# A change to a kernel

A Trainium2 kernel in raw Bass. Each change is traced through the code before it is run; then its result is given, and at the end why.

## The inputs

From the reference program:

~~~python
kernel_name = 'mk_flamingo_gated_d1_seqx_r4_5b9086'
~~~

The reference program's inputs, by name, type and shape:

~~~text
x: float32 [4, 512, 256]
ctx_1024: float32 [4, 512, 256]
g_xattn: float32 [1]
g_ffn: float32 [1]
L0_xattn_Wq: float32 [256, 256]
L0_xattn_bq: float32 [256]
L0_xattn_Wk: float32 [256, 256]
L0_xattn_bk: float32 [256]
L0_xattn_Wv: float32 [256, 256]
L0_xattn_bv: float32 [256]
L0_xattn_Wo: float32 [256, 256]
L0_xattn_bo: float32 [256]
L0_ffn_q_node_w: float32 [15, 256]
L0_ffn_q_node_b: float32 [15]
L0_ffn_q_w1: float32 [16, 256, 64]
L0_ffn_q_b1: float32 [16, 64]
L0_ffn_q_w2: float32 [16, 64, 256]
L0_ffn_q_b2: float32 [16, 256]
L0_ffn_k_node_w: float32 [15, 256]
L0_ffn_k_node_b: float32 [15]
L0_ffn_k_w1: float32 [16, 256, 64]
L0_ffn_k_b1: float32 [16, 64]
L0_ffn_k_w2: float32 [16, 64, 256]
L0_ffn_k_b2: float32 [16, 256]
L0_ffn_v_node_w: float32 [15, 256]
L0_ffn_v_node_b: float32 [15]
L0_ffn_v_w1: float32 [16, 256, 64]
L0_ffn_v_b1: float32 [16, 64]
L0_ffn_v_w2: float32 [16, 64, 256]
L0_ffn_v_b2: float32 [16, 256]
~~~

## The kernel

This version passes the check below. Parts that the changes do not touch are left out, as marked.

~~~python
import concourse.bass as bass
from concourse import mybir
from contextlib import ExitStack
F32 = mybir.dt.float32
BF16 = mybir.dt.bfloat16
I32 = mybir.dt.int32
ALU = mybir.AluOpType
ACT = mybir.ActivationFunctionType
AX = mybir.AxisListType
P = 128
B, S, D = 4, 512, 256
H, HD = 16, 16
TB = S // P
T = B * TB
KT = D // P
HG = 4
NG = H // HG
STRIP = 32
VW = HD + 1
VROW = H * VW + STRIP - VW
LEAVES, HID, DEPTH = 16, 64, 4
NODES = LEAVES - 1
SETS = 3
SLOTS = T + LEAVES - 1
NT = SETS * SLOTS
PAIRS = (SLOTS + 1) // 2
NP = SETS * PAIRS
EARLY = T - TB
GXSR = 3
ZERO_ROWS = SLOTS * P // 32
GXR = 4
YSR = 4
PR_RING = 4
PT_LAG, OUT_LAG = 3, 4
FIRST_Y = [42, 46]
Y_LAG = 3
EPS = 1e-5
MASKED = -1e30
LOWEST = -3.0e38
Q_PARTS = [0, 0, 0, 1, 1, 2]
K_PARTS = [0, 1, 2, 0, 1, 0]
ROWS = HD * len(Q_PARTS)
ROWS_MAX = ROWS + 3
WIDTH = [S - P * j for j in range(TB)]
START = [sum(WIDTH[:j]) for j in range(TB)]
SEEN = sum(WIDTH)
MAX_UNITS = [(0, [0, 1, 2, 3]), (1, [0, 1]), (1, [2, 3])] + [(i, [h]) for i in (2, 3) for h in range(HG)]
EXP_UNITS = [(j, [h]) for j in (0, 1) for h in range(HG)] + [(2, [0, 1]), (2, [2, 3]), (3, [0, 1, 2, 3])]
NU = len(MAX_UNITS)
assert NU == len(EXP_UNITS)
MAX_BANKS, EXP_BANKS = 2, 3
PV_LAG = 3
LOAD_LEAD = 3
WARM = {0: 10, 1: 6}
LEAD = 20
LN_STEPS = 14
ROUTE_STEPS = 9
NORM_AT = 16
CT_AT, XT_AT, Q_AT, K_AT = 17, 19, 22, 24
V_AT, AOT_AT, O_AT = 7, 11, 13
LN_AT, X2T_AT, NODE_AT = [None, 27, 16, 16], [None, None, 30, 28], [None, None, 34, 31]
RANK_AT = 37
X2T_LATE, NODE_LATE = 0, 2
X2T_STEP = 5
LN_PER_UNIT = 2
MINUS_AT = [13 - LEAD + 11 * n for n in range(1, 5)]
def build(nc, x, ctxt, g_x, g_f, wq, bq, wk, bk, wv, bv, wo, bo, trees, out):
# ... lines 68 to 70 left out
    parts_dram = nc.dram_tensor("parts_dram", (B, 2, 3, D, S), BF16, kind="Internal").ap()
    xs_dram = [nc.dram_tensor(f"xs_dram{s}", (SLOTS * P, D), F32, kind="Internal").ap() for s in range(SETS)]
    ys_dram = [nc.dram_tensor(f"ys_dram{s}", (SLOTS * P, D), F32, kind="Internal").ap() for s in range(SETS)]
    stack = ExitStack()
    with stack:
        def sb(name, shape, dt=F32):
            return stack.enter_context(nc.sbuf_tensor(name, shape, dt))
        def pb(name, shape, dt=F32):
            return stack.enter_context(nc.psum_tensor(name, shape, dt))
        def sem(name):
            return stack.enter_context(nc.semaphore(name))
        X = sb("X", [P, T, D])
        XS = sb("XS", [P, T, D])
        XT = sb("XT", [P, KT, S])
        CT = sb("CT", [P, KT, S])
        WQT = sb("WQT", [P, KT, D])
        WKT = sb("WKT", [P, KT, D])
        WVT = sb("WVT", [P, KT, D])
        WOT = sb("WOT", [P, KT, D])
        NODET = sb("NODET", [P, KT, SETS * NODES])
        B1T = sb("B1T", [2 * HID, SETS * LEAVES])
        Q32 = sb("Q32", [P, 4, S])
        PARTS = sb("PARTS", [P, 4, 3, S], BF16)
        QK = sb("QK", [P, 2, 2, H * S], BF16)
        VA = sb("VA", [P, 2, TB, VROW])
        PT = sb("PT", [P, 2, HG, SEEN])
        AT = sb("AT", [P, NG, S])
        OT = sb("OT", [P, 2, S])
# ... lines 99 to 122 left out
        MX = sb("MX", [P, 2, NG, TB, HG])
        MR = sb("MR", [P, 2, TB, HG])
        MP = sb("MP", [P, 2, TB, 3, HG], BF16)
        MT = sb("MT", [3 * HG, 2, S], BF16)
        SC = sb("SC", [P, T, SETS * NODES])
        POSI = sb("POSI", [P, T * SETS], I32)
        LEAFI = MX[:, :, :, :, :].rearrange("p n g t h -> p (n g t h)").bitcast(I32)[:, 0:NT]
        CX = [XS[:, TB * (B - 1):TB * B, :]] * (B - 1) + [Q32[:, 0:2, :].rearrange("p c (t d) -> p (c t) d", d=D)]
        pt0 = PT[:, 0, :, :].rearrange("p h s -> p (h s)")
        pt1 = PT[:, 1, :, :].rearrange("p h s -> p (h s)")
        RAW = [pt0[:, KT * D * n:KT * D * (n + 1)].rearrange("p (a d) -> p a d", a=KT) for n in range(4)]
        RAWN = pt1[0:SETS * NODES, 0:D]
        RAWB1 = pt1[0:SETS * LEAVES, D:D + 2 * HID]
        AOT = AT[:, 0:KT, :]
        AO = AT[:, KT:2 * KT, :].rearrange("p c (t d) -> p (c t) d", d=D)
        W1 = QK[:, 0, :, :].rearrange("p a n -> p (a n)").bitcast(F32)[:, 0:SETS * LEAVES * 2 * HID]
        W2 = [QK[:, 1, 0, :].bitcast(F32), QK[:, 1, 1, :].bitcast(F32), pt0[:, 0:LEAVES * D]]
        used = [0]
        def carve(region, cols, dt=F32):
            words = cols * (2 if dt == BF16 else 4) // 4
            used[0] += words
            part = region[:, used[0] - words:used[0]]
            return part if dt == F32 else part.bitcast(dt)
        vaf = VA[:, :, :, :].rearrange("p a t c -> p (a t c)")
        atf = AT[:, :, :].rearrange("p g s -> p (g s)")
        def va(n, t):
            return VA[:, n, t, 0:H * VW].rearrange("p (h c) -> p h c", c=VW)
        TS = T * SETS
        q32f = Q32[:, :, :].rearrange("p c s -> p (c s)")
        GO = carve(q32f, TS * NODES, BF16).rearrange("p (n k) -> p n k", k=NODES)
        LV = [carve(q32f, TS * 2 ** d, BF16).rearrange("p (n k) -> p n k", k=2 ** d) for d in (1, 2, 3, 4)]
        CUM = carve(q32f, TS * LEAVES, BF16)
        RKA = carve(q32f, EARLY * SETS * LEAVES)
        assert used[0] <= q32f.shape[1]
        used[0] = 0
        RKB = carve(atf, TB * SETS * LEAVES)
        OVER = carve(atf, TB * SETS * LEAVES)
        LEQ = carve(atf, SETS * SLOTS * 2 * LEAVES, BF16)
        LEAFF = carve(atf, SETS * SLOTS)
        assert used[0] <= atf.shape[1] and SLOTS % 2
        used[0] = 0
        GX = Q32[:, :, :].rearrange("p c s -> p (c s)").rearrange("p (n k d) -> p n k d", n=GXR, k=2)
        GXS = carve(pt1, GXSR * 2 * D).rearrange("p (n k a c) -> p n k a c", n=GXSR, k=2, a=2)
        W1S = carve(pt1, 2 * 2 * 2 * HID).rearrange("p (n k d) -> p n k d", n=2, k=2)
        HT = carve(pt1, 2 * 2 * P).rearrange("p (n k d) -> p n k d", n=2, k=2)
# ... lines 168 to 171 left out
        COUNT = carve(partsf, SETS * LEAVES, I32)
        PAGES = carve(partsf, SETS * LEAVES)
        MORE = carve(partsf, SETS * LEAVES)
        FIRST = carve(partsf, SETS * LEAVES)
        ROOM = carve(partsf, SETS * LEAVES)
        BACK = carve(partsf, SETS * LEAVES)
        STEP = carve(partsf, SETS * LEAVES)
        ENDS = carve(partsf, SETS * 2 * LEAVES)
        POSF = carve(partsf, TS)
        YS = carve(partsf, YSR * 2 * D).rearrange("p (n k d) -> p n k d", n=YSR, k=2)
        assert used[0] <= partsf.shape[1]
        YQ = [region[:, 0:T // 2 * D].rearrange("p (t d) -> p t d", d=D) for region in (vaf, atf)]
        YV = QK[:, 1, 0, :].bitcast(F32).rearrange("p (t d) -> p t d", t=T)
        def y_rows(s, t):
            return (YQ[t // (T // 2)][:, t % (T // 2), :], XS[:, t, :], YV[:, t, :])[s]
        YT = QK[:, 1, 1, :].bitcast(F32).rearrange("p (n s k c) -> p n s k c", n=2, s=2, k=KT)
        PR = Q32[:, :, :]
        PRT = QK[:, 0, 0, 0:4 * S].bitcast(F32).rearrange("p (n s) -> p n s", n=2)
# ... lines 190 to 198 left out
        def ps_y(i):
            return ps_a if i % 2 == 0 else ps_d
        def ps_xt(u):
            return ps_pv[:, :] if u % 2 == 0 else ps_exp[:, 2, :]
        def ps_prt(n):
            return ps_pv[:, :] if n % 2 == 0 else ps_exp[:, 2, :]
# ... lines 205 to 216 left out
        a_full, a_free = sem("a_full"), sem("a_free")
        d_full, d_free = sem("d_full"), sem("d_free")
# ... lines 219 to 229 left out
        exp_full, exp_free = sem("exp_full"), sem("exp_free")
# ... lines 231 to 233 left out
        xs_out = [sem(f"xs_out{s}") for s in range(SETS)]
# ... lines 235 to 237 left out
        w2_in = [sem(f"w2_in{n}") for n in range(SETS)]
        sel_ready, rank_full, pos_ready, leaf_ready = (
            sem(n) for n in ("sel_ready", "rank_full", "pos_ready", "leaf_ready"))
# ... lines 241 to 248 left out
        def front(b, names):
            return [(bank, (name, b, m)) for name in names for m, bank in enumerate("dd" if name == "v" else "ad")]
        def back(b):
            return [("a", ("aot", b, 0)), ("d", ("aot", b, 1)), ("a", ("o", b, 0)), ("d", ("o", b, 1))]
        def scores(b):
            return [("a", ("x2t", b, 0)), ("d", ("x2t", b, 1)), ("d", ("n", b, 0))]
# ... lines 255 to 279 left out
        turn = {}
# ... lines 281 to 287 left out
        def parts_done(b, c=3):
            return 2 * b + c // 2 + 1
        def claim(pe, what):
            if turn[what]:
                pe.wait_ge(emptied[bank_of[what]], turn[what])
            return scratch[bank_of[what]]
        def slots(p):
            first = SLOTS * (p // PAIRS) + 2 * (p % PAIRS)
            return [first] if p % PAIRS == PAIRS - 1 else [first, first + 1]
        def rows(p):
            first = 2 * P * (p % PAIRS)
            return slice(first, first + P * len(slots(p)))
        block = stack.enter_context(nc.Block())
        @block.sync
        def _(sp):
# ... lines 303 to 315 left out
            def bounce_out(b):
                for c in range(4):
                    sp.wait_ge(parts_dve if c % 2 else parts_ready, parts_done(b, c))
                    sp.dma_start(parts_dram[b, c // 2, :, P * (c % 2):P * (c % 2 + 1), :].rearrange("n p s -> p n s"),
                                 PARTS[:, c, :, :]).then_inc(parts_out[c // 2] if b else first_out[c % 2], 16)
            def first_bounce_in():
                for m in range(2):
                    sp.wait_ge(first_out[m], 32)
                    for s, used in enumerate((Q_PARTS, K_PARTS)):
                        for g, n in enumerate(used):
                            sp.dma_start(QK[g:ROWS:len(used), 0, s, H // 2 * S * m:H // 2 * S * (m + 1)].rearrange(
                                "p (h s) -> p h s", h=H // 2),
                                parts_dram[0, s, n, P * m:P * (m + 1), :].rearrange("(h p) s -> p h s", p=HD)
                                ).then_inc(first_in[m], 16)
            def bounce_in(b):
                if b >= 2:
                    sp.wait_ge(exp_full, NU * NG * (b - 1))
                for s, used in enumerate((Q_PARTS, K_PARTS)):
                    sp.wait_ge(parts_out[s], 32 * b)
                    for g, n in enumerate(used):
                        sp.dma_start(QK[g:ROWS:len(used), b % 2, s, :].rearrange("p (h s) -> p h s", h=H),
                                     parts_dram[b, s, n].rearrange("(h p) s -> p h s", p=HD)).then_inc(qk_in[b % 2], 16)
            def load_ctx(b):
                sp.wait_ge(a_full, turn["ct", b - 1, 0] + 1)
                sp.wait_ge(d_full, turn["ct", b - 1, 1] + 1)
                if b == B - 1:
                    sp.wait_ge(parts_ready, parts_done(b - 1))
                    sp.wait_ge(parts_dve, parts_done(b - 1))
                sp.dma_start(CX[b], cr[b]).then_inc(c_in[b], 16)
            def fill_rows(s):
                if s == 0:
                    sp.wait_ge(zero_ready, 1)
                each = ZERO_ROWS * D // P
                flat = xs_dram[s].rearrange("r d -> (r d)").rearrange("(p n e) -> p n e", p=P, e=each)
                n = SLOTS * P // ZERO_ROWS // 4
                for k in range(4):
                    sp.wait_ge(exp_full, NU * NG * s + 6 * k + 2)
                    sp.dma_start(flat[:, n * k:n * (k + 1), :],
                                 zeros[:, :].unsqueeze(1).to_broadcast([P, n, each])).then_inc(xs_zero[s], 16)
# ... lines 355 to 359 left out
            bounce_in(1)
            fill_rows(0)
            for b in range(B):
                if b + 2 < B:
                    bounce_out(b + 2)
                if b + 3 < B:
                    load_ctx(b + 3)
                if b + 2 < B:
                    bounce_in(b + 2)
                    fill_rows(b + 1)
                if b == B - 2:
                    sp.wait_ge(exp_full, NU * NG * (B - 1))
                    for s in range(SETS):
                        sp.dma_start(W1[:, LEAVES * 2 * HID * s:LEAVES * 2 * HID * (s + 1)].rearrange("p (l n) -> p l n", l=LEAVES),
                                     trees[s][2].rearrange("l (p j) h -> p l (j h)", j=2)).then_inc(w1_in, 16)
            for s in range(SETS):
                if s == 0:
                    sp.wait_ge(exp_full, NU * NG * B)
                if s == 2:
                    sp.wait_ge(pv_done, TB * NG * B)
                sp.dma_start(W2[s][0:HID, :].rearrange("p (l d) -> p l d", l=LEAVES),
                             trees[s][4].rearrange("l h d -> h l d")).then_inc(w2_in[s], 16)
                sp.dma_start(W2[s][HID + 1:P, :].rearrange("p (l d) -> p l d", l=LEAVES),
                             trees[s][4][:, 1:HID, :].rearrange("l h d -> h l d")).then_inc(w2_in[s], 16)
                sp.dma_start(W2[s][HID:HID + 1, :], trees[s][5].rearrange("(a l) d -> a (l d)", a=1)).then_inc(w2_in[s], 16)
            def load_rows(u):
                k = len(slots(u))
                if u == 0:
                    sp.wait_ge(pos_ready, 3)
                if u % PAIRS == 0:
                    sp.wait_ge(xs_out[u // PAIRS], 16 * T)
                if u >= GXR:
                    sp.wait_ge(xt_full, u - GXR + 1)
                sp.dma_start(GX[:, u % GXR, 0:k, :],
                             xs_dram[u // PAIRS][rows(u), :].rearrange("(k p) d -> p k d", p=P)
                             ).then_inc(gx_in[u % GXR], 16)
            for u in range(LOAD_LEAD):
                load_rows(u)
            for i in range(NP + GXR + 1):
                if i + LOAD_LEAD < NP:
                    load_rows(i + LOAD_LEAD)
                r = i - GXR - 1
                if r >= 0:
                    n = len(slots(r))
                    sp.wait_ge(y_free, r + 1)
                    sp.dma_start(ys_dram[r // PAIRS][rows(r), :].rearrange("(k p) d -> p k d", p=P),
                                 YS[:, r % YSR, 0:n, :]).then_inc(y_out[r % YSR], 16)
            for n in range(T):
                sp.wait_ge(out_ready, n + 1)
                sp.dma_start(outr[n // TB, :, n % TB, :], X[:, n, :]).then_inc(out_done, 16)
            sp.wait_ge(out_done, 16 * T)
        @block.gpsimd
        def _(pool):
            links = 0
            def link(ins):
                nonlocal links
                links += 1
                ins.then_inc(chain_pool, 1)
                pool.wait_ge(chain_pool, links)
            made = 0
            def const(ins):
                nonlocal made
                made += 1
                ins.then_inc(consts, 1)
                pool.wait_ge(consts, made)
            link(nc.gpsimd.memset(ident[:, :], 0.0))
            link(nc.gpsimd.affine_select(out=ident[:, :], in_=ident[:, :], compare_op=ALU.not_equal, fill=1.0,
# ... lines 427 to 444 left out
            def small(dst, src):
                pool.dma_start(dst, src).then_inc(small_in, 16)
            small(gates[:, 0:1], g_x.to_broadcast([P, 1]))
            small(gates[:, 1:2], g_f.to_broadcast([P, 1]))
            small(bvb[:, :], bv.rearrange("(a d) -> a d", a=1).to_broadcast([P, D]))
            for s in range(SETS):
                small(nbb[:, NODES * s:NODES * (s + 1)],
                      trees[s][1].rearrange("(a d) -> a d", a=1).to_broadcast([P, NODES]))
                pool.dma_start(RAWN[NODES * s:NODES * (s + 1), :], trees[s][0]).then_inc(node_in, 16)
                for k in range(2):
                    pool.dma_start(RAWB1[LEAVES * s:LEAVES * (s + 1), HID * k:HID * (k + 1)],
                                   trees[s][3]).then_inc(node_in, 16)
            small(bob[:, :], bo.rearrange("(a d) -> a d", a=1).to_broadcast([P, D]))
            def split(b):
                for c in (0, 2):
                    bank, what = ("a", "d")[c % 2], (("q", "k")[c // 2], b, c % 2)
                    pool.wait_ge(emptied[bank], turn[what] + 1)
                    link(nc.gpsimd.tensor_tensor(Q32[:, c, :], Q32[:, c, :], PARTS[:, c, 0, :], ALU.subtract))
                    link(nc.gpsimd.tensor_copy(PARTS[:, c, 1, :], Q32[:, c, :]))
                    nc.gpsimd.tensor_tensor(PARTS[:, c, 2, :], Q32[:, c, :], PARTS[:, c, 1, :],
                                            ALU.subtract).then_inc(parts_ready, 1)
                    pool.wait_ge(parts_ready, parts_done(b, c))
            split(0)
            split(1)
            nc.gpsimd.memset(zeros[:, :], 0.0).then_inc(zero_ready, 1)
            pool.wait_ge(small_in, 16 * SMALLS)
            pool.wait_ge(tanh_done, 1)
            nc.gpsimd.tensor_scalar(bob[:, :], bob[:, :], tg[:, 0:1], None, ALU.mult).then_inc(bob_ready, 1)
            pool.wait_ge(bob_ready, 1)
            for b in range(B):
                pool.wait_ge(xn_ready, XN1_TURN(b))
                xb = X[:, TB * b:TB * (b + 1), :]
                nc.gpsimd.tensor_tensor(xb, xb, bob[:, :].unsqueeze(1).to_broadcast([P, TB, D]), ALU.add).then_inc(xb_ready, 1)
                if b + 2 < B:
                    split(b + 2)
            def scatter(s, t):
                c = t * SETS + s
                if t == 0:
                    pool.wait_ge(xs_zero[s], 64)
                nc.gpsimd.indirect_dma_start(
                    out=xs_dram[s][:, :], out_offset=bass.IndirectOffsetOnAxis(ap=POSI[:, c:c + 1], axis=0),
                    in_=XS[:, t, :], in_offset=None).then_inc(xs_out[s], 16)
            pool.wait_ge(xn_ready, XN2_TURN(B - 2))
            pool.wait_ge(pos_ready, 1)
            for t in range(EARLY):
                scatter(0, t)
            pool.wait_ge(xn_ready, XN2_TURN(B - 1))
            pool.wait_ge(pos_ready, 2)
            for t in range(EARLY, T):
                scatter(0, t)
            pool.wait_ge(pos_ready, 3)
            for s in range(1, SETS):
                for t in range(T):
                    ahead = t // 2 - 2 if s == 1 else 10 + 3 * t // 4
                    if ahead > 0:
                        pool.wait_ge(h_full, ahead)
                    scatter(s, t)
            def stored(s):
                for n in range(YSR):
                    pool.wait_ge(y_out[n], 16 * len(range(n, PAIRS * (s + 1), YSR)))
            def gather_y(s, t):
                c = t * SETS + s
                nc.gpsimd.indirect_dma_start(
                    out=y_rows(s, t), out_offset=None, in_=ys_dram[s][:, :],
                    in_offset=bass.IndirectOffsetOnAxis(ap=POSI[:, c:c + 1], axis=0)).then_inc(u_in[s][t // TB], 16)
            pool.wait_ge(leaf_ready, 1)
            for s in range(2):
                stored(s)
                for t in range(T if s == 0 else 2 * TB):
                    pool.wait_ge(y_full, PAIRS * (s + 1) + 4 + t)
                    gather_y(s, t)
            stored(2)
            later = [(2, 0), (1, 2), (2, 1), (1, 3), (2, 2), (2, 3)]
            for m, (s, t) in enumerate((s, TB * b + t) for s, b in later for t in range(TB)):
                pool.wait_ge(s_full, 1 + m // 2)
                gather_y(s, t)
        @block.scalar
        def _(act):
# ... lines 523 to 525 left out
            def evac(what, dst, src, func=ACT.Copy, **kw):
                act.wait_ge(a_full, turn[what] + 1)
                nc.scalar.activation(dst, src, func, **kw).then_inc(a_free, 1)
            def evac_d(what, dst, src):
                act.wait_ge(d_full, turn[what] + 1)
                nc.scalar.activation(dst, src, ACT.Copy).then_inc(d_free, 1)
            wide = [ps[:, :].rearrange("p (a s) -> p a s", a=KT) for ps in (ps_a, ps_d)]
            def evac_parts(what, c, s):
                act.wait_ge(a_full, turn[what] + 1)
                nc.scalar.activation(Q32[:, c, :], ps_a[:, :], ACT.Identity, bias=bias[:, s, 0:1])
                nc.scalar.activation(PARTS[:, c, 0, :], ps_a[:, :], ACT.Identity, bias=bias[:, s, 0:1]
                                     ).then_inc(a_free, 1)
            def evac_xt(b):
                if b:
                    act.wait_ge(d_full, turn["k", b - 1, 1] + 1)
                evac(("xt", b, 0), XT[:, 0, :], ps_a[:, :])
            def evac_ct(b):
                if b:
                    act.wait_ge(d_full, turn["v", b - 1, 1] + 1)
                evac(("ct", b, 0), CT[:, 0, :], ps_a[:, :])
            def evac_q(b):
                if b == 0:
                    act.wait_ge(bias_done, 1)
                else:
                    act.wait_ge(parts_ready, parts_done(b - 1))
                    for n in range(2):
                        act.wait_ge(parts_out[n] if b > 1 else first_out[n], 32 * max(1, b - 1))
                evac_parts(("q", b, 0), 0, 0)
            def evac_k(b):
                evac_parts(("k", b, 0), 2, 1)
            def evac_minus_max(grp):
                if grp >= 2:
                    act.wait_ge(mt_in[grp % 2], 48 * (grp // 2))
                evac(("m", grp), MT[:, grp % 2, :], ps_a[0:3 * HG, 0:S // 2].bitcast(BF16))
            def load_minus_max(grp):
                b, hg = divmod(grp, NG)
                act.wait_ge(a_free, turn["m", grp] + 1)
                for n in range(3):
                    act.dma_start(QK[ROWS + n:ROWS + n + 1, b % 2, 0, HG * S * hg:HG * S * (hg + 1)].rearrange(
                        "p (h s) -> p h s", h=HG), MT[HG * n:HG * (n + 1), grp % 2, :]).then_inc(mt_in[grp % 2], 16)
            def evac_pv(b, hg):
                grp = NG * b + hg
                act.wait_ge(pv_done, TB * (grp + 1))
                if grp >= 2:
                    act.wait_ge(d_full, turn["t", (grp - 2) // NG, (grp - 2) % NG] + 1)
                nc.scalar.activation(OT[:, grp % 2, :], ps_pv[:, :], ACT.Copy).then_inc(ot_ready, 1)
            def evac_aot(b):
                if b:
                    act.wait_ge(d_full, turn["o", b - 1, 1] + 1)
                evac(("aot", b, 0), AOT[:, 0, :], ps_a[:, :])
# ... lines 576 to 592 left out
            for b in range(B):
                for hg in range(NG):
# ... lines 595 to 597 left out
                    for u, (j, heads) in enumerate(EXP_UNITS):
                        k = NU * grp + u
                        act.wait_ge(exp_full, k + 1)
                        w = WIDTH[j]
                        nc.scalar.activation(
# ... lines 603 to 630 left out
            evac(("x2t", B - 1, 0), XT[:, 0, :], ps_a[:, :])
            act.wait_ge(leaf_ready, 1)
            def evac_y(n):
                act.wait_ge(ta_full, n + 1)
                nc.scalar.activation(YT[:, n // 2 % 2, n % 2, 0, :], ps_exp[:, 0, :], ACT.Copy).then_inc(ta_free, 1)
# ... lines 636 to 673 left out
        def _(pe):
            pe.wait_ge(consts, 2)
            def transposes(what, srcs, idn=ident, dt=F32):
                ps = claim(pe, what)
                ps = ps[:, :] if dt == F32 else ps[:, :].bitcast(dt)
                at = 0
                for src in srcs:
                    k, m = src.shape[0], src.shape[1]
                    last = nc.tensor.transpose(ps[0:m, at:at + k], src, idn[0:k, 0:k])
                    at += k
                last.then_inc(filled[bank_of[what]], 1)
            def turn_w(n):
                pe.wait_ge(w_in[n], 16)
                transposes(("w", n), [RAW[n][:, a, P * k:P * (k + 1)] for k in range(KT) for a in range(KT)])
            def turn_x(b, halves=range(KT)):
                pe.wait_ge(xn_ready, XN1_TURN(b))
                for k in halves:
                    transposes(("xt", b, k), [XS[:, TB * b + t, P * k:P * (k + 1)] for t in range(TB)])
            def turn_ctx(b, halves=range(KT)):
                pe.wait_ge(c_in[b], 16)
                for k in halves:
                    transposes(("ct", b, k), [CX[b][:, t, P * k:P * (k + 1)] for t in range(TB)])
            def project(b, nm, wt, src, what, halves):
                for m in halves:
                    ps = claim(pe, (nm, b, m))
                    if m == 0:
                        pe.wait_ge(a_free, turn[what, b, 0] + 1)
                        pe.wait_ge(d_free, turn[what, b, 1] + 1)
                    for k in range(KT):
                        last = nc.tensor.matmul(ps[:, :], wt[:, k, P * m:P * (m + 1)], src[:, k, :],
                                                start=(k == 0), stop=(k == KT - 1))
                    last.then_inc(filled[bank_of[nm, b, m]], 1)
            def project_q(b, halves=range(KT)):
                project(b, "q", WQT, XT, "xt", halves)
            def project_k(b, halves=range(KT)):
                project(b, "k", WKT, CT, "ct", halves)
            def project_v(b, halves=range(2)):
                for u in halves:
                    ps = claim(pe, ("v", b, u))
                    for t in range(2):
                        for k in range(KT):
                            last = nc.tensor.matmul(ps[:, D * t:D * (t + 1)],
                                                    CT[:, k, P * (2 * u + t):P * (2 * u + t + 1)], WVT[:, k, :],
                                                    start=(k == 0), stop=(k == KT - 1))
                    last.then_inc(d_full, 1)
            def q_of(b, h, rows, lo, hi):
                return QK[0:rows, b % 2, 0, S * h + lo:S * h + hi]
            def k_of(b, h, rows, lo, hi):
                return QK[0:rows, b % 2, 1, S * h + lo:S * h + hi]
# ... lines 723 to 743 left out
            def exp_unit(b, n):
# ... lines 745 to 760 left out
                nc.tensor.matmul(ps[:, :, 0:P], identb[:, :], maskt[:, :].unsqueeze(1).to_broadcast([P, len(heads), P]),
                                 start=False, stop=True, skip_group_check=True).then_inc(exp_full, 1)
            def pv(b, hg, j):
                grp = NG * b + hg
                if hg == 0 and j == 0:
                    pe.wait_ge(d_free, turn["v", b, 1] + 1)
                if j == 0 and grp:
                    pe.wait_ge(ot_ready, grp)
# ... lines 769 to 776 left out
            def minus_max(grp):
                pe.wait_ge(mp_ready, grp + 1)
                transposes(("m", grp), [MP[:, grp % 2, t, :, :].rearrange("p n h -> p (n h)") for t in range(TB)], identb,
                           BF16)
            def by_token(b, hg):
                pe.wait_ge(ot_ready, NG * b + hg + 1)
                transposes(("t", b, hg), [OT[:, (NG * b + hg) % 2, P * j:P * (j + 1)] for j in range(TB)])
            def turn_ao(b):
                pe.wait_ge(d_free, turn["t", b, NG - 1] + 1)
                for k in range(KT):
                    transposes(("aot", b, k), [AO[:, t, P * k:P * (k + 1)] for t in range(TB)])
            def project_o(b, halves=range(2)):
                for u in halves:
                    ps = claim(pe, ("o", b, u))
                    if u == 0:
                        pe.wait_ge(a_free, turn["aot", b, 0] + 1)
                        pe.wait_ge(d_free, turn["aot", b, 1] + 1)
                    for t in range(2):
                        for k in range(KT):
                            last = nc.tensor.matmul(ps[:, D * t:D * (t + 1)],
                                                    AOT[:, k, P * (2 * u + t):P * (2 * u + t + 1)], WOT[:, k, :],
                                                    start=(k == 0), stop=(k == KT - 1))
                    last.then_inc(filled[bank_of["o", b, u]], 1)
            def hold(n):
                for _ in range(n):
                    nc.tensor.matmul(ps_max[:, 0, :], identb[:, :], onesb[:, :].unsqueeze(1).to_broadcast([P, TB, P]),
                                     start=True, stop=True)
            def second_norm_pe(b):
                if b == B - 1:
                    pe.wait_ge(a_free, turn["o", b, 0] + 1)
                    pe.wait_ge(d_free, turn["o", b, 1] + 1)
                else:
                    pe.wait_ge(xn_ready, XN2_TURN(b))
                rows_of = X if b == B - 1 else XS
                for k in range(KT):
                    transposes(("x2t", b, k), [rows_of[:, TB * b + t, P * k:P * (k + 1)] for t in range(TB)])
            def node_scores_pe(b):
                ps = claim(pe, ("n", b, 0))
                pe.wait_ge(a_free, turn["x2t", b, 0] + 1)
                pe.wait_ge(d_free, turn["x2t", b, 1] + 1)
                w = SETS * NODES
                for t in range(TB):
# ... lines 819 to 828 left out
            def ranks(ps, first, last):
                nc.tensor.matmul(ps, trib[:, :], sel[:, w * first:w * last], start=True, stop=False,
                                 skip_group_check=True)
                lo = 0 if first else 1
                nc.tensor.matmul(ps[:, w * lo:w * (last - first)], onesb[:, :],
                                 CUM[:, w * (first + lo - 1):w * (last - 1)], start=False, stop=True,
                                 skip_group_check=True)
            def early_ranks():
                pe.wait_ge(sel_ready, 1)
                pe.wait_ge(max_free, NU * NG * B)
                ranks(ps_max[:, 0, 0:T // 2 * w], 0, T // 2)
                ranks(ps_max[:, 1, 0:(EARLY - T // 2) * w], T // 2, EARLY)
                nc.tensor.matmul(ps_max[:, 1, (EARLY - T // 2) * w:(EARLY - T // 2 + 1) * w], onesb[:, :],
                                 CUM[:, w * (EARLY - 1):w * EARLY], start=True, stop=True,
                                 skip_group_check=True).then_inc(rank_full, 1)
# ... lines 844 to 849 left out
            turn_w(2)
            pe.wait_ge(a_free, turn["w", 2] + 1)
            project_v(0)
            turn_w(3)
# ... lines 854 to 914 left out
            by_token(B - 1, NG - 1)
            pe.wait_ge(pos_ready, 1)
            hold(2)
            turn_ao(B - 1)
            hold(3)
            project_o(B - 1)
            hold(4)
            second_norm_pe(B - 1)
            hold(3)
            node_scores_pe(B - 1)
            pe.wait_ge(exp_free, NU * NG * B)
            pe.wait_ge(sel_ready, 2)
            ranks(ps_exp[:, 0, 0:TB * w], EARLY, T)
            nc.tensor.matmul(ps_exp[:, 1, 0:w], onesb[:, :], CUM[:, w * (T - 1):w * T], start=True,
                             stop=True).then_inc(rank_full, 1)
            pe.wait_ge(w1_in, 48)
            pe.wait_ge(leaf_ready, 1)
            def turn_y(n):
                b, s = divmod(n, 2)
                pe.wait_ge(u_in[s][b], 16 * TB)
                for k in range(KT):
                    if n:
                        pe.wait_ge((ta_free, td_free)[k], n)
                    for t in range(TB):
                        last = nc.tensor.transpose(ps_exp[:, k, P * t:P * (t + 1)],
                                                   y_rows(s, TB * b + t)[:, P * k:P * (k + 1)], ident[:, :])
                    last.then_inc((ta_full, td_full)[k], 1)
            leaf = {}
            for i in range(NP + 2):
                if i < NP:
                    pe.wait_ge(gx_in[i % GXR], 16 * (i // GXR + 1))
                    if i >= 2:
# ... lines 947 to 972 left out
                if 0 <= r < NP:
                    for s in range(SETS):
                        if SLOTS * s in slots(r):
                            pe.wait_ge(w2_in[s], 48)
                    pe.wait_ge(ht_free, r + 1)
                    if r >= 2:
# ... lines 979 to 1020 left out
        def _(dve):
            links = 0
            def link(ins):
                nonlocal links
                links += 1
                ins.then_inc(chain_dve, 1)
                dve.wait_ge(chain_dve, links)
# ... lines 1028 to 1051 left out
            def normed(n):
                return nc.vector.tensor_scalar(XS[:, n, :], X[:, n, :], mv[:, n, 0:1], y0[:, n:n + 1],
                                               ALU.subtract, ALU.mult)
            def second_norm(b, step):
                if step < LN_STEPS:
                    row_stats(TB * b, TB * (b + 1), step)
                elif step < LN_STEPS + TB:
                    ins = normed(TB * b + step - LN_STEPS)
                    if step == LN_STEPS + TB - 1:
                        ins.then_inc(xn_ready, 1)
            def norm_in(b):
                if b == B - 1:
                    dve.wait_ge(a_full, turn["ct", b - 1, 0] + 1)
                    dve.wait_ge(d_full, turn["ct", b - 1, 1] + 1)
                for t in range(TB):
                    last = normed(TB * b + t)
                last.then_inc(xn_ready, 1)
            def evac(what, fn):
                dve.wait_ge(d_full, turn[what] + 1)
                fn().then_inc(d_free, 1)
            def copy(dst, src):
                return lambda: nc.vector.tensor_copy(dst, src)
            wide = ps_d[:, :].rearrange("p (a s) -> p a s", a=KT)
            def evac_parts(what, c, s):
                dve.wait_ge(d_full, turn[what] + 1)
                link(nc.vector.tensor_scalar(PARTS[:, c, 0, :], ps_d[:, :], bias[:, s, 1:2], None, ALU.add))
                nc.vector.scalar_tensor_tensor(out=Q32[:, c, :], in0=ps_d[:, :], scalar=bias[:, s, 1:2],
                                               in1=PARTS[:, c, 0, :], op0=ALU.add, op1=ALU.subtract).then_inc(d_free, 1)
            def split(what, c):
                dve.wait_ge(d_free, turn[what] + 1)
                link(nc.vector.tensor_copy(PARTS[:, c, 1, :], Q32[:, c, :]))
                nc.vector.tensor_tensor(PARTS[:, c, 2, :], Q32[:, c, :], PARTS[:, c, 1, :],
                                        ALU.subtract).then_inc(parts_dve, 1)
            def evac_xt(b):
                evac(("xt", b, 1), copy(XT[:, 1, :], ps_d[:, :]))
            def evac_ct(b):
                evac(("ct", b, 1), copy(CT[:, 1, :], ps_d[:, :]))
            def evac_q(b):
                if b:
                    dve.wait_ge(parts_ready, parts_done(b - 1))
                    for n in range(2):
                        dve.wait_ge(parts_out[n] if b > 1 else first_out[n], 32 * max(1, b - 1))
                evac_parts(("q", b, 1), 1, 0)
            def evac_k(b):
                evac_parts(("k", b, 1), 3, 1)
            def evac_v(b, halves=range(2)):
                if b >= 2:
                    dve.wait_ge(pv_done, TB * NG * (b - 1))
                for u in halves:
                    dve.wait_ge(d_full, turn["v", b, u] + 1)
                    for t in range(2):
                        last = nc.vector.tensor_tensor(va(b % 2, 2 * u + t)[:, :, 0:HD],
                                                       ps_d[:, D * t:D * (t + 1)].rearrange("p (h c) -> p h c", h=H),
                                                       bvb[:, :].rearrange("p (h c) -> p h c", h=H), ALU.add)
                    last.then_inc(d_free, 1)
            def take_max(b, n):
                hg, (i, heads) = n // NU, MAX_UNITS[n % NU]
# ... lines 1109 to 1121 left out
            def split_max(grp):
                b, hg = divmod(grp, NG)
                dve.wait_ge(max_free, NU * (grp + 1))
                if grp >= 2:
                    dve.wait_ge(a_full, turn["m", grp - 2] + 1)
                m = [MP[:, grp % 2, :, n, :] for n in range(3)]
                link(nc.vector.tensor_scalar(MR[:, 0], MX[:, b % 2, hg], -1.0, None, ALU.mult))
                link(nc.vector.tensor_copy(m[0], MR[:, 0]))
                link(nc.vector.tensor_tensor(MR[:, 1], MR[:, 0], m[0], ALU.subtract))
                link(nc.vector.tensor_copy(m[1], MR[:, 1]))
                nc.vector.tensor_tensor(m[2], MR[:, 1], m[1], ALU.subtract).then_inc(mp_ready, 1)
            def maxima(k):
                if 0 <= k < NU * NG * B:
                    take_max(k // (NU * NG), k % (NU * NG))
                    if k % NU == NU - 1:
                        split_max(k // NU)
            def normalise(b, hg):
                if hg == 0 and b:
                    dve.wait_ge(a_full, turn["aot", b - 1, 0] + 1)
                    dve.wait_ge(d_full, turn["aot", b - 1, 1] + 1)
                dve.wait_ge(d_full, turn["t", b, hg] + 1)
                o = ps_d[:, :].rearrange("p (n c) -> p n c", c=STRIP)
                link(nc.vector.reciprocal(rden[:, :], o[:, :, HD]))
                nc.vector.tensor_tensor(
                    AO[:, :, HG * HD * hg:HG * HD * (hg + 1)].rearrange("p t (h c) -> p t h c", c=HD),
                    o[:, :, 0:HD].rearrange("p (t h) c -> p t h c", h=HG),
                    rden[:, :].rearrange("p (t h) -> p t h", h=HG).unsqueeze(3).to_broadcast([P, TB, HG, HD]),
                    ALU.mult).then_inc(d_free, 1)
            def evac_aot(b):
                evac(("aot", b, 1), copy(AOT[:, 1, :], ps_d[:, :]))
# ... lines 1152 to 1169 left out
            def evac_scores(b):
                w = SETS * NODES
                dve.wait_ge(d_full, turn["n", b, 0] + 1)
                if b == B - 2:
                    nc.vector.tensor_copy(node_sum[:, :], ps_d[:, w * TB:w * (TB + 1)])
                for t in range(TB):
                    n = TB * b + t
                    if b == B - 1:
                        last = nc.vector.scalar_tensor_tensor(
                            out=SC[:, n, :], in0=ps_d[:, w * t:w * (t + 1)], scalar=y0[:, n:n + 1], in1=SC[:, n, :],
                            op0=ALU.mult, op1=ALU.add)
                    else:
                        last = nc.vector.tensor_tensor(SC[:, n, :], ps_d[:, w * t:w * (t + 1)], nbb[:, :], ALU.add)
                last.then_inc(d_free, 1)
            def score_shift(b):
                lo, hi = TB * b, TB * (b + 1)
                link(nc.vector.scalar_tensor_tensor(out=shift[:, :], in0=mv[:, lo:hi, 0], scalar=-1.0, in1=y0[:, lo:hi],
                                                    op0=ALU.mult, op1=ALU.mult))
                for t in range(TB):
                    last = nc.vector.scalar_tensor_tensor(out=SC[:, lo + t, :], in0=node_sum[:, :], scalar=shift[:, t:t + 1],
                                                          in1=nbb[:, :], op0=ALU.mult, op1=ALU.add)
                link(last)
# ... lines 1192 to 1234 left out
            def route(first, last, step):
                lo, hi = SETS * first, SETS * last
                if step == 0:
                    dve.wait_ge(d_free, turn["n", last // TB - 1, 0] + 1)
                    if first == 0:
                        dve.wait_ge(parts_ready, parts_done(B - 1))
                    link(nc.vector.tensor_scalar(GO[:, lo:hi, :].rearrange("p n k -> p (n k)"),
                                                 SC[:, first:last, :].rearrange("p t n -> p (t n)"), 0.0, None, ALU.is_ge))
                elif step == 1:
                    link(nc.vector.tensor_copy(LV[0][:, lo:hi, 1], GO[:, lo:hi, 0]))
                elif step == 2:
                    link(nc.vector.tensor_scalar(LV[0][:, lo:hi, 0], GO[:, lo:hi, 0], -1.0, 1.0, ALU.mult, ALU.add))
                elif step < ROUTE_STEPS:
                    d, c = (step - 1) // 2, step % 2
                    child = LV[d][:, lo:hi, :].rearrange("p n (k c) -> p n k c", c=2)
                    if c:
                        link(nc.vector.tensor_tensor(child[:, :, :, 1], LV[d - 1][:, lo:hi, :],
                                                     GO[:, lo:hi, 2 ** d - 1:2 ** (d + 1) - 1], ALU.mult))
                    else:
                        link(nc.vector.tensor_tensor(child[:, :, :, 0], LV[d - 1][:, lo:hi, :], child[:, :, :, 1],
                                                     ALU.subtract))
                elif step < ROUTE_STEPS + last - first:
                    t = first + step - ROUTE_STEPS
                    if t == 0:
                        ins = nc.vector.tensor_copy(CUM[:, 0:w], sel[:, 0:w])
                    else:
                        ins = nc.vector.tensor_tensor(CUM[:, w * t:w * (t + 1)], CUM[:, w * (t - 1):w * t],
                                                      sel[:, w * t:w * (t + 1)], ALU.add)
                    if t == last - 1:
                        ins.then_inc(sel_ready, 1)
                        if last < T:
                            dve.wait_ge(sel_ready, 1)
                    else:
                        link(ins)
            sel4 = LV[3].rearrange("p (t s) k -> p t s k", s=SETS)
            posf, posi = (v.rearrange("p (t s) -> p t s", s=SETS) for v in (POSF, POSI[:, :]))
            ends = ENDS.rearrange("p (s n k) -> p s n k", s=SETS, n=2)
            def of_leaf(v, lo, hi, tiles):
                return v.rearrange("p (s k) -> p s k", s=SETS)[:, lo:hi, :].unsqueeze(1).to_broadcast(
                    [P, tiles, hi - lo, LEAVES])
            def by_tile(v, tiles):
                return v.rearrange("p (t s k) -> p t s k", t=tiles, s=SETS)
            def count_pages(total):
                link(nc.vector.tensor_scalar(COUNT, total, float(P - 1), None, ALU.add))
                link(nc.vector.tensor_scalar(COUNT, COUNT, 7, None, ALU.arith_shift_right))
            def store_places(rank4, first, last, lo, hi):
                at = slice(first, last)
                link(nc.vector.tensor_tensor(rank4, rank4, sel4[:, at, lo:hi, :], ALU.mult))
                link(nc.vector.tensor_reduce(posf[:, at, lo:hi], rank4, AX.X, ALU.add))
                nc.vector.tensor_copy(posi[:, at, lo:hi], posf[:, at, lo:hi]).then_inc(pos_ready, 1)
            def early_places():
                w, half = SETS * LEAVES, T // 2
                nc.vector.memset(ONE16, 1.0)
                dve.wait_ge(rank_full, 1)
                count_pages(ps_max[:, 1, (EARLY - half) * w:(EARLY - half + 1) * w])
                link(nc.vector.tensor_copy(PAGES, COUNT))
                for s in range(SETS):
                    last = nc.vector.tensor_tensor_scan(ends[:, s, 0, :], ONE16, PAGES[:, LEAVES * s:LEAVES * (s + 1)],
                                                        0.0, ALU.mult, ALU.add)
                link(last)
                link(nc.vector.tensor_tensor(FIRST.rearrange("p (s k) -> p s k", s=SETS), ends[:, :, 0, :],
                                             PAGES.rearrange("p (s k) -> p s k", s=SETS), ALU.subtract))
                rank4 = by_tile(RKA, EARLY)
                for lo, hi, ps in ((0, half, ps_max[:, 0, 0:half * w]), (half, EARLY, ps_max[:, 1, 0:(EARLY - half) * w])):
                    last = nc.vector.scalar_tensor_tensor(
                        out=rank4[:, lo:hi], in0=of_leaf(FIRST, 0, SETS, hi - lo), scalar=float(P), op0=ALU.mult,
                        op1=ALU.add, in1=by_tile(ps, hi - lo))
                link(last)
                store_places(rank4, 0, EARLY, 0, SETS)
                link(nc.vector.tensor_scalar(ROOM, PAGES, float(P), None, ALU.mult))
                for s in range(SETS):
                    last = nc.vector.tensor_scalar(BACK[:, LEAVES * s:LEAVES * (s + 1)],
                                                   FIRST[:, LEAVES * s:LEAVES * (s + 1)],
                                                   ends[:, s, 0, LEAVES - 1:LEAVES], None, ALU.subtract)
                link(last)
# ... lines 1310 to 1333 left out
            def leaf_list():
# ... lines 1335 to 1347 left out
                link(nc.vector.scalar_tensor_tensor(out=LEAFF, in0=each[:, :, LEAVES - 1], scalar=-float(LEAVES),
                                                    in1=LEAFF, op0=ALU.mult, op1=ALU.add))
                nc.vector.tensor_scalar(LEAFI, LEAFF, float(LEAVES - 1), None, ALU.min).then_inc(leaf_ready, 1)
            for b in range(B):
                for k in range(NU * NG + (PV_LAG if b == B - 1 else 0)):
# ... lines 1353 to 1380 left out
                        if k == K_AT + 2:
                            evac_k(b + 2)
                        if k == K_AT + 3:
                            split(("k", b + 2, 1), 3)
                    if b and k >= LN_AT[b]:
                        for step in range(LN_PER_UNIT):
                            second_norm(b - 1, LN_PER_UNIT * (k - LN_AT[b]) + step)
                    if b == 2 and k == X2T_LATE + 1:
                        evac(("x2t", 0, 1), copy(XT[:, 1, :], ps_d[:, :]))
                    if b == 2 and k == NODE_LATE + 1:
                        evac_scores(0)
                    if b >= 2 and k == X2T_AT[b] + 2:
                        evac(("x2t", b - 1, 1), copy(XT[:, 1, :], ps_d[:, :]))
                    if b >= 2 and k == NODE_AT[b] + 2:
                        evac_scores(b - 1)
                    if b == B - 1 and k == NODE_AT[b] + 3:
                        for step in range(ROUTE_STEPS + EARLY):
                            route(0, EARLY, step)
                    if b == B - 1 and k == RANK_AT + 1:
                        early_places()
            normalise(B - 1, NG - 1)
            evac_aot(B - 1)
            evac_back(B - 1)
            for step in range(1, X2T_STEP):
                second_norm(B - 1, step)
            evac(("x2t", B - 1, 1), copy(XT[:, 1, :], ps_d[:, :]))
            for step in range(X2T_STEP, LN_STEPS):
                second_norm(B - 1, step)
            score_shift(B - 1)
            evac_scores(B - 1)
            for step in range(ROUTE_STEPS + TB):
                route(T - TB, T, step)
            for step in range(LN_STEPS, LN_STEPS + TB):
                second_norm(B - 1, step)
            def fin_row(r):
                dve.wait_ge(o_full, r + 1)
                nc.vector.scalar_tensor_tensor(out=X[:, r, :], in0=ps_y(r)[:, 0:D], scalar=rd[:, r, 1:2],
                                               in1=X[:, r, :], op0=ALU.mult, op1=ALU.add).then_inc(out_ready, 1)
            late_places()
            leaf_list()
            dve.wait_ge(leaf_ready, 1)
            dve.wait_ge(w1_in, 48)
            def leaves_of(i):
                return [nc.vector.value_load(LEAFI[0:1, j:j + 1], min_val=0, max_val=LEAVES - 1)
                        for j in slots(i)]
            def evac_y(n):
                dve.wait_ge(td_full, n + 1)
                nc.vector.tensor_copy(YT[:, n // 2 % 2, n % 2, 1, :], ps_exp[:, 1, :]).then_inc(td_free, 1)
# ... lines 1429 to 1466 left out
SMALLS = 4 + 3
def XN1_TURN(b):
    return [1, 2, 3, 4][b]
def XN2_TURN(b):
    return [5, 6, 7, 8][b]
_INS = (["x", "ctx_1024", "g_xattn", "g_ffn"]
        + [f"L0_xattn_{n}" for n in ("Wq", "bq", "Wk", "bk", "Wv", "bv", "Wo", "bo")]
        + [f"L0_ffn_{t}_{n}" for t in "qkv" for n in ("node_w", "node_b", "w1", "b1", "w2", "b2")])
def kernel(**inputs):
# ... lines 1476 to 1481 left out
    for name in _INS:
        a = _np.ascontiguousarray(inputs[name])
        arrays[f"in_{name}_dram"] = a
        args.append(nc.dram_tensor(f"in_{name}_dram", a.shape, _mybir.dt.from_np(a.dtype), kind="ExternalInput").ap())
    out = nc.dram_tensor("out_dram", (B, S, D), _mybir.dt.float32, kind="ExternalOutput").ap()
    trees = [args[12 + 6 * s:18 + 6 * s] for s in range(SETS)]
# ... lines 1488 to 1491 left out
~~~

## The check

Each version is built for the chip and then run in the instruction-level simulator with its race detector on. The run must end, and the outputs must be finite and agree with the reference within bounds. A version can fail by a data race, a semaphore race, a deadlock, NaN or inf, wrong values, a read of memory that it has not written, or a refusal by the build. The simulator fills memory that was never written with NaN and refuses most reads of bytes that still belong to an earlier tile.

## Change 1, to the kernel above

~~~diff
--- before.py
+++ after.py
@@ -372,6 +372,9 @@
                     for s in range(SETS):
                         sp.dma_start(W1[:, LEAVES * 2 * HID * s:LEAVES * 2 * HID * (s + 1)].rearrange("p (l n) -> p l n", l=LEAVES),
                                      trees[s][2].rearrange("l (p j) h -> p l (j h)", j=2)).then_inc(w1_in, 16)
+            def other_rows(s):
+                sp.dma_start(W2[s][HID + 1:P, :].rearrange("p (l d) -> p l d", l=LEAVES),
+                             trees[s][4][:, 1:HID, :].rearrange("l h d -> h l d")).then_inc(w2_in[s], 16)
             for s in range(SETS):
                 if s == 0:
                     sp.wait_ge(exp_full, NU * NG * B)
@@ -379,8 +382,8 @@
                     sp.wait_ge(pv_done, TB * NG * B)
                 sp.dma_start(W2[s][0:HID, :].rearrange("p (l d) -> p l d", l=LEAVES),
                              trees[s][4].rearrange("l h d -> h l d")).then_inc(w2_in[s], 16)
-                sp.dma_start(W2[s][HID + 1:P, :].rearrange("p (l d) -> p l d", l=LEAVES),
-                             trees[s][4][:, 1:HID, :].rearrange("l h d -> h l d")).then_inc(w2_in[s], 16)
+                if s < 2:
+                    other_rows(s)
                 sp.dma_start(W2[s][HID:HID + 1, :], trees[s][5].rearrange("(a l) d -> a (l d)", a=1)).then_inc(w2_in[s], 16)
             def load_rows(u):
                 k = len(slots(u))
@@ -398,6 +401,8 @@
             for i in range(NP + GXR + 1):
                 if i + LOAD_LEAD < NP:
                     load_rows(i + LOAD_LEAD)
+                if i == PAIRS:
+                    other_rows(2)
                 r = i - GXR - 1
                 if r >= 0:
                     n = len(slots(r))
@@ -486,7 +491,13 @@
                     in_=XS[:, t, :], in_offset=None).then_inc(xs_out[s], 16)
             pool.wait_ge(xn_ready, XN2_TURN(B - 2))
             pool.wait_ge(pos_ready, 1)
+            paced = {2: (exp_full, NU * NG * B), 4: (d_free, turn["t", B - 1, NG - 1] + 1),
+                     5: (a_free, turn["aot", B - 1, 0] + 1), 6: (a_free, turn["o", B - 1, 0] + 1),
+                     7: (d_free, turn["o", B - 1, 1] + 1), 8: (d_free, turn["x2t", B - 1, 1] + 1),
+                     10: (d_free, turn["n", B - 1, 0] + 1)}
             for t in range(EARLY):
+                if t in paced:
+                    pool.wait_ge(*paced[t])
                 scatter(0, t)
             pool.wait_ge(xn_ready, XN2_TURN(B - 1))
             pool.wait_ge(pos_ready, 2)
@@ -927,8 +938,14 @@
             ranks(ps_exp[:, 0, 0:TB * w], EARLY, T)
             nc.tensor.matmul(ps_exp[:, 1, 0:w], onesb[:, :], CUM[:, w * (T - 1):w * T], start=True,
                              stop=True).then_inc(rank_full, 1)
+            pe.wait_ge(pos_ready, 2)
+            hold(8)
+            for t in range(EARLY, T):
+                pe.wait_ge(xs_out[0], 16 * (t + 1))
+                hold(5)
+            pe.wait_ge(leaf_ready, 1)
+            hold(6)
             pe.wait_ge(w1_in, 48)
-            pe.wait_ge(leaf_ready, 1)
             def turn_y(n):
                 b, s = divmod(n, 2)
                 pe.wait_ge(u_in[s][b], 16 * TB)
@@ -1260,7 +1277,7 @@
                     else:
                         ins = nc.vector.tensor_tensor(CUM[:, w * t:w * (t + 1)], CUM[:, w * (t - 1):w * t],
                                                       sel[:, w * t:w * (t + 1)], ALU.add)
-                    if t == last - 1:
+                    if t == last - 1 and last > T // 2:
                         ins.then_inc(sel_ready, 1)
                         if last < T:
                             dve.wait_ge(sel_ready, 1)
@@ -1393,9 +1410,11 @@
                         evac(("x2t", b - 1, 1), copy(XT[:, 1, :], ps_d[:, :]))
                     if b >= 2 and k == NODE_AT[b] + 2:
                         evac_scores(b - 1)
+                    if b == B - 1 and 6 <= k < 6 + ROUTE_STEPS + T // 2:
+                        route(0, T // 2, k - 6)
                     if b == B - 1 and k == NODE_AT[b] + 3:
-                        for step in range(ROUTE_STEPS + EARLY):
-                            route(0, EARLY, step)
+                        for step in range(ROUTE_STEPS + EARLY - T // 2):
+                            route(T // 2, EARLY, step)
                     if b == B - 1 and k == RANK_AT + 1:
                         early_places()
             normalise(B - 1, NG - 1)
~~~

### Trace

1. The diff, hunk by hunk.
- SP: new `other_rows(s)` wraps the DMA into `W2[s][HID + 1:P]`, incrementing `w2_in[s]` by 16.
- SP: the set loop calls it only for s < 2.
- SP: the store/load loop calls `other_rows(2)` at `i == PAIRS`.
- Pool: `paced` adds waits on `exp_full`, `a_free` and `d_free` before early scatters 2, 4, 5, 6, 7, 8 and 10.
- PE: new waits on `pos_ready` and `xs_out[0]`, with holds into `ps_max[:, 0, :]`; the `leaf_ready` wait moves ahead of `w1_in`.
- DVE `route`: the `sel_ready` increment is conditioned on `last > T // 2`.
- DVE main loop: routing is split into tiles 0..7 (b = 3, k = 6..22) and tiles 8..11 (k = 34). It touches `GO`, `LV` and `CUM` in `Q32`.

2. Constants: T = 16, TB = 4, EARLY = 12, SLOTS = 31, PAIRS = 16, NP = 48, NU = 11, NU*NG = 44, GXR = 4, LOAD_LEAD = 3.

3. Late `other_rows(2)`. `W2[2]` is `pt0[:, 0:4096]`. Can PT still be in use? SP passed `sp.wait_ge(pv_done, TB * NG * B)` in the s = 2 trip, before the row loop begins, so every PV read is over. Rows 65..127 are disjoint from rows 0..63 and row 64. The count on `w2_in[2]` remains 3 × 16 = 48. PE waits for 48 only when slot 62 is in `slots(r)`, which is r = 32.

4. Can that delay close a cycle? At i = 16, SP first does `load_rows(19)`, which waits `xt_full` 16. Earlier trips waited `xs_out[1]` 256 (u = 16, at i = 13) and `y_free` up to 11 (r = 10, at i = 15). Those belong to pairs up to 15, whose leaf work needs `w2_in[0]`, whose three DMAs are issued before the loop. `xs_out[1]` needs pool scatters paced by `h_full` up to 7 - 2 = 5, below pair 32. No cycle runs through `w2_in[2]`.

5. Pool pacing. Can a paced event depend on a scatter held back? The last is `d_free` at `turn["n", B - 1, 0] + 1`, incremented by DVE in `evac_scores(B - 1)`. Its PE side waits on `pos_ready` 1, the `a_free`/`d_free` turns and the second-norm transposes of X, none of them on `xs_out`. SP reads `xs_out[0]` only in `load_rows(0)`. The bodies of `evac_back` and `node_scores_pe` are partly left out; the printed lines show no cycle. The `turn` keys "t", "aot", "o", "x2t" and "n" are ones already indexed elsewhere.

6. Could a paced `d_free` wait be met by the wrong increment? ACT and DVE both increment it, but PE claims the bank with `pe.wait_ge(emptied[bank_of[what]], turn[what])`, so turn n+1 is not filled before turn n is emptied. The increments are ordered by that chain.

7. Delayed scatters read `XS[:, t, :]` and `POSI`. XS is overwritten by `gather_y(1, t)`, issued after `stored(0)`, whose stores come from rows loaded after `xs_out[0]` reached 256. The reads are complete by then.

8. `route(0, 8, k - 6)`: k = 6..22 gives steps 0..16, exactly 9 + 8. Step 0 waits on `turn["n", 1, 0] + 1`; `evac_scores(1)` runs at b = 2, k = 36, and `evac_scores(0)` at b = 2, k = 3, so SC tiles 0..7 exist. Step 16 is t = 7: `t == last - 1 and last > T // 2` is false for last = 8, so the else branch links it. No early `sel_ready` is produced.

9. `route(T // 2, EARLY, step)`: steps 0..12, waiting on turn n of batch 2, which is evacuated at k = 33. At step 9, t = 8 reads `CUM[:, w * 7:w * 8]`, linked in step 8. At t = 11, last = 12 gives `sel_ready` 1 and a wait for 1. The final call has last = 16 and gives 2. PE's waits for 1 and 2 still match, and `early_ranks` at 37 follows k = 34.

10. Is Q32 free at b = 3, k = 6? `CX[3]` and the Q/K parts of batch 3 are consumed in trip b = 1. Step 0 with first = 0 waits `parts_ready` for `parts_done(3)` = 8, the last Pool split, which is after ACT's writes; DVE's own splits of components 1 and 3 were issued in trip b = 1, k = 25 and 27, with many linked operations since. The second call has first = 8 and skips that wait, but the first call has already met it. GX loads wait for `pos_ready` 3. The region closes.

11. PE holds. `hold` writes `ps_max[:, 0, :]`, one 512-column bank. Its rank contents were read before `pos_ready` 1, and `hold(2)` overwrote them after that wait in the old code too. The second rank set is in `ps_exp`, a different tensor. Parts of `late_places` and `leaf_list` are left out; the printed writes give them nothing else to read from that bank. `pos_ready` 2 needs `rank_full` 2, which PE issued before waiting. The moved `leaf_ready` wait needs only DVE work.

12. The new loop is `for t in range(EARLY, T): pe.wait_ge(xs_out[0], 16 * (t + 1))`. The thresholds are 208, 224, 240 and 256. All sixteen scatters increment the same semaphore: `.then_inc(xs_out[s], 16)`. Does anything keep scatter 13 from running before scatter 12 has completed?

13. Pool's trip for t = 12..15 is a bare `scatter(0, t)`. After `pos_ready` 2 it issues all four with no wait on `xs_out[0]`. PE's wait is on another queue and holds back nothing on Pool. With 12 and 13 in flight together, the sixteen increments needed to pass from 192 to 208 can come partly from each. If scatters 10 or 11 are unfinished, theirs mix in as well.

14. Does queue order rescue it? The Trainium skill's page "DMA: Bandwidth & Descriptors" states that nothing orders DMAs across the 16 engines, and that two DMAs in flight sharing one semaphore let an intermediate threshold pass before the earlier DMA has landed. The threshold 208 therefore names no particular scatter. The final 256 is determinate, being the total.

15. Is the ambiguous wait harmless because only dummy matmuls follow? For values, yes: `hold(5)` reads `identb` and `onesb`, and later work has its own waits. The check also counts a wait that different increments can meet, whatever data follows. The other printed shared DMA waits are totals (`xs_zero[s]` 64, `w1_in` 48, `w2_in` 48, `SLOTS`-side `xs_out` at `16 * T`) or rings such as `gx_in` and `y_out` whose next DMA is gated by consumption. The new loop has no such gate.

16. Weighing. The routing split, late weight rows, pacing waits and holds all close. No deadlock or data fault appears on the printed lines. The fault left is the set of intermediate waits at 208, 224 and 240 on `xs_out[0]`, with ungated scatters in flight on it. The forecast is a semaphore race at the first of them, PE's wait for 208. The remaining doubt is whether the detector treats same-queue Pool DMAs as ordered.

Verdict before the run: it fails with a semaphore race (chance of passing: 27 in 100).

### Result

The version failed with a semaphore race.

~~~text
SemaphoreRace: PE (I-5459) waits for semaphore $149 xs_out0 >= 208, which can be met by Pool (I-574) (incremented it to 16), Pool (I-577) (incremented it to 32), Pool (I-581) (incremented it to 48), Pool (I-584) (incremented it to 64), Pool (I-588) (incremented it to 80), Pool (I-592) (incremented it to 96), Pool (I-596) (incremented it to 112), Pool (I-600) (incremented it to 128), Pool (I-604) (incremented it to 144), Pool (I-607) (incremented it to 160), Pool (I-611) (incremented it to 176), Pool (I-614) (incremented it to 192), Pool (I-619) (incremented it to 208) and also by Pool (I-584) (incremented it to 64), Pool (I-588) (incremented it to 80), Pool (I-592) (incremented it to 96), Pool (I-596) (incremented it to 112), Pool (I-600) (incremented it to 128), Pool (I-604) (incremented it to 144), Pool (I-607) (incremented it to 160), Pool (I-611) (incremented it to 176), Pool (I-614)
~~~

## Trying a fix

Steps 12 to 14 found this: PE (I-5459) waits for `xs_out0 >= 208`. The first printed set runs from Pool (I-574) to (I-619); the second, cut in the message, starts at (I-584). Only the total, 256, is unambiguous without serialising Pool's scatters.

~~~diff
--- before.py
+++ after.py
@@ -942,5 +942,6 @@
             hold(8)
             for t in range(EARLY, T):
-                pe.wait_ge(xs_out[0], 16 * (t + 1))
+                if t == T - 1:
+                    pe.wait_ge(xs_out[0], 16 * T)
                 hold(5)
             pe.wait_ge(leaf_ready, 1)
~~~

All sixteen increments are needed for 256, and the printed code adds none beyond them, so PE's remaining wait has one possible set. It is the old wait of the last trip, so no new cycle arises; the twenty holds remain, fifteen before it and five after. A second fault hidden behind the first, likely in the earlier routing, the late rows or left-out readers of `ps_max`, is the remaining risk and looks modest. Chance of passing: 84 in 100.

The patched version passed the check.

The pass confirms that the wait for the total removes the reported race. The patched version was not run on a chip. The patch cures the fault: the three intermediate waits are gone. It gives up their pacing, so fifteen of the loop's twenty matmuls no longer follow the scatters. The printed code shows no other place to mend. The forecast's worries about left-out lines were guesses, and no hunk was tested alone.

## Why change 1 failed

The rule comes from the message and the race detector's treatment of a wait for at least a count. With equal increments of 16 like these, one that the wait did not count is safe only when it is ordered after the wait or after the increments that were counted. A later scatter is ordered after neither, since Pool issues it without waiting on `xs_out[0]` or on anything that PE does after its own wait. Before the change, the only printed wait on that semaphore was SP's, for `16 * T`, which leaves no increment uncounted.

On a chip, likely only the checker objects (not run). The early waits release only `hold(5)`, whose matmuls read `identb` and `onesb`. The rows' real consumer, `load_rows(0)`, waits for 256 on its own, and later PE work keeps its own waits.

The trace in hindsight. The forecast was right. Steps 12 to 14 decided it, and they hold. Step 13 names only scatters 10 to 13 as ones whose increments can mix. The message is wider, since its second set leaves out the first three scatters, which the pacing waits do not order either: those waits order only when a scatter is issued. The doubt in step 16, whether Pool DMAs on one queue count as ordered, is settled for this wait: the increments of these scatters do not. Steps 5 and 11 rested partly on left-out lines (`evac_back`, `node_scores_pe`, `late_places`, `leaf_list`). The patched version keeps the split routing, the late weight rows and the Pool pacing, and together they passed the check.

To carry over. When a change adds a wait on a semaphore that several DMAs in flight share, check that its threshold is the total of all increments that can have been issued by then or that the issuer is held until the earlier DMAs complete, even if the wait only paces dummy work.
